# Moving the second row-pair of double 1 to the fast three-product convolution, with the ACT, DVE, Pool and PE schedules of the first two doubles rearranged

A Trainium2 kernel in raw Bass, reviewed for correctness before it was run.

## The reference

~~~python
import numpy as np
import jax
import jax.numpy as jnp
def _softmax(x, axis=-1):
    return jax.nn.softmax(x, axis=axis)
def _gelu(x):
    return jax.nn.gelu(x, approximate=True)
def _silu(x):
    return jax.nn.silu(x)
def _sigmoid(x):
    return jax.nn.sigmoid(x)
def _layernorm(x, axis=-1, eps=1e-05):
    m = jnp.mean(x, axis=axis, keepdims=True)
    v = jnp.var(x, axis=axis, keepdims=True)
    return (x - m) / jnp.sqrt(v + eps)
def _scatter_add(tgt, idx, src, axis=0):
    return tgt.at[idx].add(src)
def _segment_sum(src, seg, n):
    return jax.ops.segment_sum(src, seg, n)
kernel_name = 'mk_adaln_ffn_d1_seqx_r4_aed725'
def setup_inputs(seed: int=0):
    np.random.seed(seed)
    _w = jnp.asarray
    def _rec_inputs():
        import jax
        import jax.numpy as jnp
        _rk = jax.random.key(seed)
        x = -0.000125 + 0.9999 * jax.random.normal(jax.random.fold_in(_rk, 1), (32, 64, 1024), jnp.float32)
        _lenS = 64 - jax.random.randint(jax.random.fold_in(_rk, 7), (32,), 0, max(1, 64 // 4) + 1, jnp.int32)
        _lenS2 = 64 - jax.random.randint(jax.random.fold_in(_rk, 8), (32,), 0, max(1, 64 // 4) + 1, jnp.int32)
        cond_128 = 0.0061147 + 1.02565 * jax.random.normal(jax.random.fold_in(_rk, 11), (32, 128), jnp.float32)
        fside_S_0 = -0.022604 + 0.987366 * jax.random.normal(jax.random.fold_in(_rk, 12), (64,), jnp.float32)
        return (x, cond_128, fside_S_0)
    x, cond_128, fside_S_0 = _rec_inputs()
    def _L0_cond_setup():
        import jax, jax.numpy as jnp
        import numpy as np
        from jax import lax
        N, C_IN, L = (32, 64, 1024)
        C_OUT, K, GROUPS = (64, 9, 4)
        C_DIM, PAD, STRIDE = (128, 4, 1)
        key = jax.random.key(seed)
        k1, k2, k3, k4, k5 = jax.random.split(key, 5)
        x = jax.random.normal(k1, (N, C_IN, L), dtype=jnp.float32)
        c = jax.random.normal(k2, (N, C_DIM), dtype=jnp.float32)
        weight = jax.random.normal(k3, (C_OUT, C_IN // GROUPS, K), dtype=jnp.float32)
        c_weight = jax.random.normal(k4, (C_OUT, C_DIM), dtype=jnp.float32)
        bias = jax.random.normal(k5, (C_OUT,), dtype=jnp.float32)
        return {'x': x, 'c': c, 'weight': weight, 'c_weight': c_weight, 'bias': bias}
    _L0_cond_all = _L0_cond_setup()
    _L0_cond_in = {k: v for k, v in _L0_cond_all.items() if k in ('weight', 'c_weight')}
    del _L0_cond_all
    def _L0_ffn_setup():
        import jax, jax.numpy as jnp
        import numpy as np
        import math
        IN_DIM = 1024
        FEATURES = 1024
        BATCH, SEQ = (8, 512)
        key = jax.random.key(seed)
        kx, kk = jax.random.split(key)
        x = jax.random.normal(kx, (BATCH, SEQ, IN_DIM), dtype=jnp.float32)
        kernel = jax.random.randint(kk, (IN_DIM, FEATURES), 0, 2) > 0
        scale = jnp.asarray(1.0 / math.sqrt(IN_DIM), dtype=jnp.float32)
        return {'x': x, 'kernel': kernel, 'scale': scale}
    _L0_ffn_all = _L0_ffn_setup()
    _L0_ffn_in = {k: v for k, v in _L0_ffn_all.items() if k in ('kernel', 'scale')}
    del _L0_ffn_all
    return {'x': x, 'cond_128': cond_128, 'fside_S_0': fside_S_0, 'L0_cond_weight': _L0_cond_in['weight'], 'L0_cond_c_weight': _L0_cond_in['c_weight'], 'L0_ffn_kernel': _L0_ffn_in['kernel'], 'L0_ffn_scale': _L0_ffn_in['scale']}
def reference(x, cond_128, fside_S_0, L0_cond_weight, L0_cond_c_weight, L0_ffn_kernel, L0_ffn_scale):
    import jax
    import jax.numpy as jnp
    def _L0_cond_ref(x, c, weight, c_weight, bias):
        import jax, jax.numpy as jnp
        import numpy as np
        from jax import lax
        N, C_IN, L = (32, 64, 1024)
        C_OUT, K, GROUPS = (64, 9, 4)
        C_DIM, PAD, STRIDE = (128, 4, 1)
        out = lax.conv_general_dilated(x, weight, window_strides=(STRIDE,), padding=[(PAD, PAD)], dimension_numbers=('NCH', 'OIH', 'NCH'), feature_group_count=GROUPS)
        ctx = jnp.einsum('nd,od->no', c, c_weight)
        out = out + ctx[:, :, None] + bias[None, :, None]
        return out
    def _L0_ffn_ref(x, kernel, scale):
        import jax, jax.numpy as jnp
        import numpy as np
        import math
        IN_DIM = 1024
        FEATURES = 1024
        BATCH, SEQ = (8, 512)
        w = kernel.astype(x.dtype) * 2.0 - 1.0
        return scale * jnp.einsum('bsi,if->bsf', x, w)
    x = x + _L0_ffn_ref(_L0_cond_ref(x, cond_128, L0_cond_weight, L0_cond_c_weight, fside_S_0), L0_ffn_kernel, L0_ffn_scale)
    return x
_drawn_inputs = setup_inputs
def setup_inputs(seed=0):
    import zlib
    import numpy as np
    out = dict(_drawn_inputs(seed))
    spreads = {}
    factors = {}
    for name, (base, spread) in spreads.items():
        noise = np.random.default_rng([zlib.crc32(name.encode()), seed]).standard_normal(out[name].shape)
        drawn = base * np.exp(spread * noise) if base else spread * noise
        out[name] = jnp.asarray(drawn.astype(out[name].dtype))
    for name, factor in factors.items():
        out[name] = (out[name] * factor).astype(out[name].dtype)
    return out
~~~

## The kernel before

This version passed the check below.

Parts that the change does not touch are left out, as marked.

~~~python
import concourse.bass as bass
from concourse import mybir
from contextlib import ExitStack
F32 = mybir.dt.float32
F32R = mybir.dt.float32r
ALU = mybir.AluOpType
ACT = mybir.ActivationFunctionType
P = 128
N, C, L = 32, 64, 1024
TAPS, PAD, GROUPS = 9, 4, 4
CG = C // GROUPS
B = P // CG
M = L // B
K = M // 2
PITCH = 136
BLK_PITCH = 136
PAIRS = N * C // P
DOUBLES = PAIRS // 2
SLOTS = 12
NG = 2 * GROUPS
KH = B // 2
D = 128
BANK = 512
FH = L // BANK
PIECE = BANK // 2
WARM = 14, 2
T = 2 * B
FIRST_BLOCKS = {("ACT", 0): (2, 3), ("SP", 0): (0, 1), ("POOL", 1): (4, 5), ("SP", 1): (6,), ("ACT", 1): (7,)}
FIRST_ORDER = (2, 0, 3, 1), (4, 6, 5, 7)
EARLY = 4
Q_SPLIT = 5
PLAIN = (("A12", "B21", "A"), ("A12", "B22", "B"), ("A22", "B21", "C"), ("A22", "B22", "E"), ("A11", "B11", "A"),
         ("A11", "B12", "B"), ("A21", "B11", "C"), ("A21", "B12", "E"))
FAST_FROM = 1, 2
CONV_AFTER = {5: 0, 6: 1}
PLAIN_SUMS = {"A": (0, 0), "B": (0, 1), "C": (1, 0), "E": (1, 1)}
PLAIN_BANK = {"P2": "B", "P1": "A", "P5": "C"}
PLAIN_DONE = {"A": 5, "B": 6, "C": 7, "E": 8}
OPERANDS = "A11", "A12", "S1", "S2", "S3", "S4", "A22"
SPLITS = {"A": ("A11", "A12"), "S12": ("S1", "S2"), "S34": ("S3", "S4"), "A22": ("A22",)}
SPLIT_OF = {k: of for of, ks in SPLITS.items() for k in ks}
PRODUCTS = "P1", "P2", "P3", "P4", "P5", "P6", "P7"
OPERAND_OF = {"P1": "A11", "P2": "A12", "P3": "S4", "P4": "A22", "P5": "S1", "P6": "S2", "P7": "S3"}
PRODUCT_OF = {operand: name for name, operand in OPERAND_OF.items()}
SIGNS_OF = {"P1": "B11", "P2": "B21", "P3": "B22", "P4": "T4", "P5": "T1", "P6": "T2", "P7": "T3"}
SUMS = {"C11_P2": (0, 0, "B"), "C11_P1": (0, 0, "A"), "C12_A": (0, 1, "A"), "C22_C": (1, 1, "C"),
        "C22_A": (1, 1, "A"), "C12_C": (0, 1, "C"), "C21_A": (1, 0, "A")}
PRODUCT_READ = {"C11_P2": "P2", "C11_P1": "P1", "C12_A": "P6", "C22_C": "P5", "C22_A": "P7", "C12_C": "P3",
                "C21_A": "P4"}
def conv_product_kernel(nc, x, cond, bias, weight, c_weight, w_bool, scale, shift_dram, out):
# ... lines 51 to 53 left out
    with ctx:
        def sb(name, shape, dt=F32):
            return ctx.enter_context(nc.sbuf_tensor(name, shape, dt))
        def ps(name, shape):
            return ctx.enter_context(nc.psum_tensor(name, shape, F32))
        def sem(name):
            return ctx.enter_context(nc.semaphore(name))
# ... lines 61 to 83 left out
        toeplitz = sb("toeplitz", [P, 3, GROUPS, B, CG])
        warm = sb("warm", [P, BANK], mybir.dt.bfloat16)
        cond_nat = sb("cond_nat", [N, D])
        cw_nat = sb("cw_nat", [C, D])
        cond_t = sb("cond_t", [D, N])
        cw_t = sb("cw_t", [D, C])
        bias_rows = sb("bias_rows", [N, C])
        ones = sb("ones", [N, P])
        early_rows = sb("early_rows", [N, EARLY, C])
        act_warm = sb("act_warm", [C, 1])
        shift_rows = sb("shift_rows", [N, C])
        shift_0 = sb("shift_0", [P, 2 * EARLY, C])
        shift = sb("shift", [P, PAIRS, C])
        scale_col = sb("scale_col", [P, 1])
        scale2_col = sb("scale2_col", [P, 1])
        ps_conv = ps("ps_conv", [P, 3, GROUPS, B, CG])
        bank = {k: ps(f"ps_{k}", [P, BANK])[:, :] for k in ("A", "B", "C")}
        ps_toep = ps("ps_toep", [P, 2, B, C])
        ps_last = ps_toep.rearrange("r s u o -> r s (u o)")
        bank["E"] = ps_last[:, 0]
        ps_small = ps_conv[:, 2].rearrange("d g u o -> d (g u o)")
        ps_cond = ps_small[:, 0:N]
        ps_cw = ps_small[:, N:N + C]
# ... lines 107 to 111 left out
        w_in = [sem(f"w_in{half}") for half in range(2)]
        x_first = [sem(f"x_first{j}") for j in range(4)]
        x_in = [sem(f"x_in{s}") for s in range(2)]
        blk_first = [[sem(f"blk_first{r}_{a}") for a in range(NG)] for r in range(2)]
        blk_in = [[sem(f"blk_in{s}_{h}") for h in range(2)] for s in range(2)]
        blk_early = sem("blk_early")
        y_in = [sem(f"y_in{s}") for s in range(2)]
        ident_zero, ident_ok, taps_zero, pads_ok, scale_ok, early_done, early_ok = map(
            sem, ("ident_zero", "ident_ok", "taps_zero", "pads_ok", "scale_ok", "early_done", "early_ok"))
        next_in = sem("next_in")
        exp_ok, toep_done, toep_ok, small_done, small_ok, ctx_done, shift_ok, shift_out = map(
            sem, ("exp_ok", "toep_done", "toep_ok", "small_done", "small_ok", "ctx_done", "shift_ok", "shift_out"))
        both_ok = sem("both_ok")
        sign_ok = {k: sem(f"sign_ok_{k}") for k in signs}
        conv_done = [sem(f"conv_done{r}") for r in range(2)]
        y_ok = sem("y_ok")
        hi_0 = {k: sem(f"hi_0_{k}") for k in ("A11", "A12", "A21", "A22")}
        lo_0 = {k: sem(f"lo_0_{k}") for k in hi_0}
        plain_done, plain_summed = sem("plain_done"), {k: sem(f"plain_summed_{k}") for k in PLAIN_SUMS}
        phase_ok = [sem(f"phase_ok{r}") for r in range(2)]
        dif_ok = [sem(f"dif_ok{r}") for r in range(2)]
        odd_ok = [sem(f"odd_ok{r}") for r in range(2)]
# ... lines 134 to 142 left out
        block = ctx.enter_context(nc.Block())
        def runs(d, ahead):
            return d + ahead // 2 < DOUBLES
        def last(d):
            return d == DOUBLES - 1
        def fast(d, r):
            return d >= FAST_FROM[r]
        def earlier(d, r):
            return max(0, d - FAST_FROM[r])
        def order(d, r):
            return earlier(d, 0) + earlier(d, 1) + (r if fast(d, 0) else 0)
        def line(d, r, lo_, hi_):
            return x_nat[:, (2 * d + r) % SLOTS, lo_:hi_]
        def row(ap, d, r):
# ... lines 157 to 161 left out
        def wait_y(eng, d, r):
            if fast(d, r):
                eng.wait_ge(y_in[r], 16 * 4 * (earlier(d, r) + 1))
            else:
                eng.wait_ge(y_ok, 12)
        def wait_blocks(eng, d, r, h):
            if d == 0:
                for a in FIRST_ORDER[h]:
                    eng.wait_ge(blk_first[r][a], 16)
            elif (d, r, h) == (1, 0, 1):
                eng.wait_ge(blk_early, 16 * GROUPS)
            else:
                eng.wait_ge(blk_in[r][h], 16 * GROUPS * (d - 1 if (r, h) == (0, 1) else d))
        def to_block(eng, r, a, landed):
            i, g = a // GROUPS, a % GROUPS
            eng.dma_start(x_blk[r][:, 2 * g + i, 0:M + 1], x_phase[r][a * CG:(a + 1) * CG, :, 0:M + 1]
                          ).then_inc(landed, 16)
        def first_blocks(eng, of, r):
            eng.wait_ge(phase_ok[r], B)
            for h in range(2):
                for a in FIRST_BLOCKS.get((of, h), ()):
# ... lines 183 to 218 left out
        def _(sp):
            def load(d, r, landed):
                if 2 * d + r >= SLOTS:
                    sp.wait_ge(stored[2 * d + r - SLOTS], 16)
                sp.dma_start(line(d, r, PAD, PAD + L), row(x_pairs, d, r)).then_inc(landed, 16)
            def to_blocks(d, r):
                if fast(d - 1, r):
                    sp.wait_ge(dif_ok[r], 2 * earlier(d, r))
                    sp.wait_ge(odd_ok[r], earlier(d, r))
                else:
                    sp.wait_ge(conv_done[r], 2 * d)
                sp.wait_ge(phase_ok[r], B * (d + 1))
                for a in range(NG):
                    to_block(sp, r, a, blk_in[r][a // GROUPS])
            def store(d, r):
# ... lines 234 to 237 left out
                else:
                    for k, (of, f, b) in SUMS.items():
                        if of == r and not (last(d) and k == "C21_A"):
                            sp.wait_ge(summed[k], d)
                sp.dma_start(row(out_pairs, d, r), line(d, r, PAD, PAD + L)).then_inc(stored[2 * d + r], 16)
            def store_last(d):
                for k in ("C22_C", "C22_A"):
                    sp.wait_ge(summed[k], d)
                sp.dma_start(out_pairs[2 * d + 1][:, BANK:L], line(d, 1, *columns(1))).then_inc(stored[2 * d + 1], 16)
                for piece in range(2):
                    sp.wait_ge(tail_ok, piece + 2)
# ... lines 249 to 274 left out
            sp.wait_ge(conv_done[0], 2)
            sp.wait_ge(phase_ok[0], 2 * B)
            for a in range(GROUPS):
                to_block(sp, 0, a, blk_in[0][0])
# ... lines 279 to 285 left out
        def _(pool):
            pool.dma_start(bias_rows[:, :], bias.to_broadcast([N, C])).then_inc(bias_in, 16)
            nc.gpsimd.memset(ident[:, :], 0.0).then_inc(ident_zero, 1)
            pool.wait_ge(ident_zero, 1)
            nc.gpsimd.affine_select(out=ident[:, :], in_=ident[:, :], compare_op=ALU.not_equal, fill=1.0,
                                    base=0, pattern=[[-1, C]], channel_multiplier=1).then_inc(ident_ok, 1)
            nc.gpsimd.memset(ones[:, :], 1.0).then_inc(ones_ok, 1)
            nc.gpsimd.memset(x_nat[:, :, 0:PAD], 0.0).then_inc(pads_ok, 1)
            nc.gpsimd.memset(x_nat[:, :, PAD + L:PAD + L + PAD], 0.0).then_inc(pads_ok, 1)
            pool.dma_start(scale_col[:, :], scale.to_broadcast([P, 1])).then_inc(scale_in, 16)
            first_blocks(pool, "POOL", 0)
            first_blocks(pool, "POOL", 1)
            shift_by_image = shift_dram.rearrange("a (i j o) -> (a i) j o", i=2, j=PAIRS)
            pool.wait_ge(shift_ok, 1)
            pool.dma_start(shift_by_image.rearrange("i j o -> j i o"), shift_rows[:, :]).then_inc(shift_out, 16)
            pool.wait_ge(x_first[2], 16)
            for h in range(2):
                wait_blocks(pool, 0, 0, h)
            nc.gpsimd.tensor_copy(x_phase[0][:, :, 0:M + 1],
                                  x_nat[:, 2, :].rearrange("r (m q) -> r q m", q=B)).then_inc(phase_ok[0], B)
            pool.wait_ge(conv_done[0], 2)
            pool.wait_ge(phase_ok[0], 2 * B)
            for a in range(GROUPS, NG):
                to_block(pool, 0, a, blk_early)
            pool.wait_ge(shift_out, 16)
            for i in range(2):
                pool.dma_start(shift_0[:, EARLY + i:2 * EARLY:2],
                               shift_by_image[i:i + 1, 2:4].to_broadcast([P, 2, C])).then_inc(next_in, 16)
            for i in range(2):
                pool.dma_start(shift[i * K:(i + 1) * K].rearrange("p j o -> p (j o)"),
                               shift_by_image[i:i + 1].rearrange("i j o -> i (j o)").to_broadcast([K, PAIRS * C])
                               ).then_inc(shift_in, 16)
            def differences(d, r):
                if earlier(d, r):
                    pool.wait_ge(m_done[0], order(d - 1, r) + 1)
                    pool.wait_ge(m_done[2], order(d - 1, r) + 1)
                elif r == 1:
                    for k in ("B11", "B12", "B21", "B22", "T3"):
                        pool.wait_ge(sign_ok[k], KH)
                for h in range(2):
                    wait_blocks(pool, d, r, h)
                if r == 1 and d > 1:
                    pool.wait_ge(s_ok["S4"], d - 1)
                for e in range(2):
                    nc.gpsimd.tensor_tensor(dif[r][:, e], x_blk[r][:, :, e:e + M:2], x_blk[r][:, :, e + 1:e + 1 + M:2][:, :, 0:K],
                                            ALU.subtract).then_inc(dif_ok[r], 1)
            for d in range(1, DOUBLES):
                for r in range(2):
                    if fast(d, r):
                        differences(d, r)
        @block.scalar
        def _(act):
# ... lines 338 to 342 left out
            act.wait_ge(pads_ok, 2)
            act.wait_ge(x_first[0], 16)
            first_phases(nc.scalar.copy, slice(Q_SPLIT, B)).then_inc(phase_ok[0], B - Q_SPLIT)
            first_blocks(act, "ACT", 0)
            act.wait_ge(toep_done, 1)
            toeplitz_of(nc.scalar.copy, 0).then_inc(toep_ok, 1)
            first_blocks(act, "ACT", 1)
            def sign(k):
                rows = 0 if k[1] == "2" else KH
                f = int(k[2]) - 1
                nc.scalar.activation(signs[k][:, :, :], w_bytes[:, rows:rows + KH, f * BANK:(f + 1) * BANK],
                                     ACT.Copy, bias=-0.5, scale=1.0).then_inc(sign_ok[k], KH)
            def to_phases(d, r):
                if d == 1:
                    act.wait_ge(x_first[2 + r], 16)
                else:
                    act.wait_ge(x_in[r], 16 * (d - 1))
                for h in range(2):
                    wait_blocks(act, d - 1, r, h)
                nc.scalar.copy(x_phase[r][:, :, 0:M + 1],
                               line(d, r, 0, PAD + L + PAD).rearrange("r (m q) -> r q m", q=B)).then_inc(phase_ok[r], B)
            def odd_blocks(d, r):
                if earlier(d, r):
                    act.wait_ge(m_done[1], order(d - 1, r) + 1)
                elif r == 1:
                    for k in ("B11", "B12", "B21", "B22", "T3"):
                        act.wait_ge(sign_ok[k], KH)
                for h in range(2):
                    wait_blocks(act, d, r, h)
                nc.scalar.copy(odd[r], x_blk[r][:, :, 1:1 + M:2]).then_inc(odd_ok[r], 1)
            def to_parity(d, r):
                if d == 1:
                    for k in (("A11", "A12") if r == 0 else ("A21", "A22")):
# ... lines 376 to 380 left out
                for p, made in ((0, y_even_ok), (1, y_odd_ok)):
                    act.wait_ge(made, order(d, r) + 1)
                    for i in range(2):
                        act.dma_start(y_sum[r][p::2, i], y_two[r][i * K:(i + 1) * K, p]).then_inc(y_in[r], 16)
            def high_0(k):
                act.wait_ge(y_ok, 3 if k == "A12" else 4 * int(k[1]))
                nc.scalar.copy(images(hi[k]), operand(k)).then_inc(hi_0[k], 1)
            def high_part(k, d):
# ... lines 389 to 396 left out
                else:
                    act.wait_ge(plain_done, {"A": 6, "S12": 1, "S34": 8, "A22": 4}[k])
                nc.scalar.copy(parts(hi_all, k), group(k)).then_inc(hi_ok[k], 1)
            def step(d):
# ... lines 401 to 414 left out
            def first_double():
                act.wait_ge(w_in[0], 16)
                sign("B21")
                sign("B22")
                high_0("A12")
                high_0("A22")
                high_0("A11")
                high_0("A21")
                act.wait_ge(w_in[1], 16)
                sign("B11")
                to_phases(1, 1)
                sign("B12")
                odd_blocks(1, 0)
                to_phases(2, 0)
                to_parity(1, 0)
                to_phases(2, 1)
                high_part("A", 1)
                odd_blocks(2, 0)
                high_part("S12", 1)
            first_double()
            for d in range(1, DOUBLES):
                step(d)
        @block.vector
        def _(dve):
            nc.vector.memset(warm[:, :], 0.0).then_inc(warm_ok, 1)
            nc.vector.memset(taps_exp, 0.0).then_inc(taps_zero, 1)
            dve.wait_ge(pads_ok, 2)
            dve.wait_ge(x_first[0], 16)
            first_phases(nc.vector.tensor_copy, slice(0, Q_SPLIT)).then_inc(phase_ok[0], Q_SPLIT)
            dve.wait_ge(taps_zero, 1)
            dve.wait_ge(taps_in, 16)
            for half in range(2):
                expand_taps(nc.vector.tensor_copy, half * B // 2, (half + 1) * B // 2).then_inc(exp_ok, 1)
            dve.wait_ge(x_first[1], 16)
            nc.vector.tensor_copy(x_phase[1][:, :, 0:M + 1],
                                  x_nat[:, 1, :].rearrange("r (m q) -> r q m", q=B)).then_inc(phase_ok[1], B)
            dve.wait_ge(toep_done, 2)
            toeplitz_of(nc.vector.tensor_copy, 1).then_inc(toep_ok, 1)
            dve.wait_ge(small_done, 2)
            nc.vector.tensor_copy(cond_t[:, :], ps_cond).then_inc(small_ok, 1)
            nc.vector.tensor_copy(cw_t[:, :], ps_cw).then_inc(small_ok, 1)
            dve.wait_ge(ctx_done, 1)
            dve.wait_ge(bias_in, 16)
            nc.vector.tensor_tensor(shift_rows[:, :], ps_ctx, bias_rows[:, :], ALU.add).then_inc(shift_ok, 1)
            dve.wait_ge(shift_ok, 1)
            dve.wait_ge(ident_ok, 1)
# ... lines 461 to 463 left out
            dve.wait_ge(early_done, 1)
            nc.vector.tensor_copy(shift_0[:, 0:EARLY].rearrange("m n o -> m (n o)"), ps_early).then_inc(early_ok, 1)
            def sign_sums(k, left, op, right, u=slice(0, KH)):
                nc.vector.tensor_tensor(signs[k][:, u, :], left, right, op).then_inc(sign_ok[k], u.stop - u.start)
            def plain(k, u=slice(0, KH)):
                return signs[k][:, u, :].bitcast(F32)
            def add_shift(d, r, i):
                dve.wait_ge(conv_done[r], 2 * d + i + 1)
                if i == 0 and d == 0:
                    dve.wait_ge(early_ok, 1)
                elif i == 0:
                    dve.wait_ge(next_in, 32)
                if d == 1 and i == 0:
                    for k in (("A11", "A12") if r == 0 else ("A21", "A22")):
                        dve.wait_ge(lo_0[k], 1)
                pieces = [(slice(0, B), 2)]
                if (d, r, i) == (0, 0, 1):
                    pieces = [(slice(KH, B), 1), (slice(0, KH), 1)]
                for u, halves in pieces:
                    nc.vector.tensor_tensor(
                        y_sum[r][:, i, u].rearrange("m u (g o) -> m g u o", g=GROUPS), part(d, r, i)[:, :, u],
                        shift_0[:, 4 * d + 2 * r + i].rearrange("m (g o) -> m g o", g=GROUPS).unsqueeze(2)
                        .to_broadcast([P, GROUPS, u.stop - u.start, CG]), ALU.add).then_inc(y_ok, halves)
            def low_0(k):
                dve.wait_ge(hi_0[k], 1)
                nc.vector.tensor_tensor(images(lo[k]), operand(k), images(hi[k]).bitcast(F32), ALU.subtract
                                        ).then_inc(lo_0[k], 1)
            def fast_y(d, r):
                n = order(d, r)
                even, uneven = (y_two[r][:, p].rearrange("m u (g o) -> m g u o", g=GROUPS) for p in range(2))
                dve.wait_ge(m_done[1], n + 1)
                dve.wait_ge(shift_in, 32)
                if earlier(d, r):
                    dve.wait_ge(y_in[r], 16 * 4 * earlier(d, r))
                nc.vector.tensor_tensor(uneven, ps_conv[:, 1],
                                        shift[:, 2 * d + r].rearrange("m (g o) -> m g o", g=GROUPS).unsqueeze(2)
                                        .to_broadcast([P, GROUPS, B, CG]), ALU.add).then_inc(mid_ok, 1)
                dve.wait_ge(mid_ok, n + 1)
                dve.wait_ge(m_done[0], n + 1)
                nc.vector.tensor_tensor(even, ps_conv[:, 0], uneven, ALU.add).then_inc(y_even_ok, 1)
                dve.wait_ge(m_done[2], n + 1)
                nc.vector.tensor_tensor(uneven, uneven, ps_conv[:, 2], ALU.subtract).then_inc(y_odd_ok, 1)
            def combine(k, d):
                left, op, right = {"S1": ("A21", ALU.add, "A22"), "S2": ("S1", ALU.subtract, "A11"),
                                   "S3": ("A11", ALU.subtract, "A21"), "S4": ("A12", ALU.subtract, "S2")}[k]
                if d == 1:
                    dve.wait_ge(toep_done, 2)
                if k in ("S1", "S3"):
                    for r in range(2):
                        wait_y(dve, d, r)
                if d > 1:
                    dve.wait_ge(lo_ok[SPLIT_OF[k]], d - 1)
                for part in (left, right):
                    if part in s_ok:
                        dve.wait_ge(s_ok[part], d)
                nc.vector.tensor_tensor(operand(k), operand(left), operand(right), op).then_inc(s_ok[k], 1)
            def low_part(k, d):
                dve.wait_ge(hi_ok[k], d)
                if d > 1:
                    for part in SPLITS[k]:
                        dve.wait_ge(done[PRODUCT_OF[part]], d - 1)
                else:
                    dve.wait_ge(plain_done, {"A": 6, "S12": 1, "S34": 8, "A22": 4}[k])
                nc.vector.tensor_tensor(parts(lo_all, k), group(k), parts(hi_all, k).bitcast(F32), ALU.subtract
                                        ).then_inc(lo_ok[k], 1)
            def sum_up(k, d):
                r, f, b = SUMS[k]
                dve.wait_ge(done[PRODUCT_READ[k]], d)
# ... lines 532 to 535 left out
                nc.vector.scalar_tensor_tensor(there, bank[b], scale2_col[:, :], there,
                                               ALU.mult, ALU.add).then_inc(summed[k], 1)
            def finish_last(d):
                dve.wait_ge(done["P7"], d)
                there = line(d, 1, *columns(0))
                nc.vector.scalar_tensor_tensor(there, bank["A"], scale2_col[:, :], there,
                                               ALU.mult, ALU.add).then_inc(tail_ok, 1)
                dve.wait_ge(tail_ok, 1)
                for piece in range(2):
# ... lines 545 to 547 left out
                    nc.vector.scalar_tensor_tensor(there, ps_last[:, piece, 0:PIECE], scale2_col[:, :], there,
                                                   ALU.mult, ALU.add).then_inc(tail_ok, 1)
            def plain_sum(b):
                r, f = PLAIN_SUMS[b]
                dve.wait_ge(plain_done, PLAIN_DONE[b])
# ... lines 553 to 555 left out
            def first_double():
                add_shift(0, 0, 0)
                add_shift(0, 0, 1)
                low_0("A12")
                add_shift(0, 1, 0)
                add_shift(0, 1, 1)
                dve.wait_ge(scale_in, 16)
                nc.vector.tensor_scalar(scale2_col[:, :], scale_col[:, :], 2.0, 0.0, ALU.mult, ALU.add
                                        ).then_inc(scale_ok, 1)
                low_0("A22")
                low_0("A11")
                low_0("A21")
                dve.wait_ge(toep_ok, 2)
                nc.vector.tensor_tensor(toeplitz[:, 2], toeplitz[:, 0], toeplitz[:, 1], ALU.add).then_inc(both_ok, 1)
                for half in range(2):
                    dve.wait_ge(w_in[half], 16)
                sign_sums("T3", w_bytes[:, 0:KH, BANK:L], ALU.subtract, w_bytes[:, KH:B, BANK:L])
                dve.wait_ge(sign_ok["T3"], KH)
                dve.wait_ge(sign_ok["B11"], KH)
                sign_sums("T2", plain("T3"), ALU.add, plain("B11"))
                dve.wait_ge(scale_ok, 1)
                plain_sum("A")
                fast_y(1, 0)
                plain_sum("B")
                dve.wait_ge(sign_ok["T2"], KH)
                dve.wait_ge(sign_ok["B22"], KH)
                sign_sums("T1", plain("B22"), ALU.subtract, plain("T2"))
                plain_sum("C")
                add_shift(1, 1, 0)
                add_shift(1, 1, 1)
                low_part("A", 1)
                for k in s_sum:
                    combine(k, 1)
                low_part("S12", 1)
            def last_signs(u):
                dve.wait_ge(sign_ok["B21"], KH)
                dve.wait_ge(plain_done, len(PLAIN))
                sign_sums("T4", plain("B21", u), ALU.subtract, plain("T2", u), u)
            def step(d):
                if d > 1:
                    sum_up("C21_A", d - 1)
                    combine("S3", d)
                    low_part("S12", d)
                    combine("S4", d)
                if d > 1:
                    sum_up("C11_P2", d)
                    sum_up("C11_P1", d)
                if runs(d, 2):
                    fast_y(d + 1, 0)
                if d == 1:
                    sum_up("C11_P2", d)
                    sum_up("C11_P1", d)
                low_part("A22", d)
                if runs(d, 2):
                    fast_y(d + 1, 1)
                if d == 1:
                    plain_sum("E")
                    last_signs(slice(0, KH // 2))
                if last(d):
                    low_part("S34", d)
                    for k in ("C22_C", "C12_A", "C12_C", "C22_A"):
                        sum_up(k, d)
                    finish_last(d)
                else:
                    sum_up("C12_A", d)
                    low_part("S34", d)
                    sum_up("C22_C", d)
                    if d == 1:
                        last_signs(slice(KH // 2, KH))
                    sum_up("C22_A", d)
                    low_part("A", d + 1)
                    combine("S1", d + 1)
                    sum_up("C12_C", d)
                    combine("S2", d + 1)
            first_double()
            for d in range(1, DOUBLES):
                step(d)
        @block.tensor
        def _(pe):
            def keep_busy(count):
                for _ in range(count):
                    nc.tensor.matmul(bank["A"], warm[:, 0:P], warm[:, :], start=True, stop=True)
            pe.wait_ge(warm_ok, 1)
            keep_busy(WARM[0])
            pe.wait_ge(ident_ok, 1)
            pe.wait_ge(exp_ok, 1)
            for s in range(2):
                for u in range(B):
                    if (s, u) == (0, B // 2):
                        pe.wait_ge(exp_ok, 2)
                    now = nc.tensor.transpose(ps_toep[:, s, u], taps_exp[:, B * s + u].rearrange("o c q -> o (c q)"),
                                              ident[:, :])
                now.then_inc(toep_done, 1)
            pe.wait_ge(small_in, 32)
            nc.tensor.transpose(ps_cond, cond_nat[:, :], ident[0:N, 0:N]).then_inc(small_done, 1)
            nc.tensor.transpose(ps_cw, cw_nat[:, :], ident[:, :]).then_inc(small_done, 1)
            keep_busy(WARM[1])
            def contexts():
                pe.wait_ge(small_ok, 2)
                nc.tensor.matmul(ps_ctx, cond_t[:, :], cw_t[:, :], start=True, stop=True).then_inc(ctx_done, 1)
            def early_shift():
                pe.wait_ge(ones_ok, 1)
                pe.wait_ge(rows_ok, 1)
                nc.tensor.matmul(ps_early, ones[:, :], early_rows[:, :, :].rearrange("k n o -> k (n o)"),
                                 start=True, stop=True).then_inc(early_done, 1)
            def conv(d, r):
                for h in range(2):
                    if d > 0:
                        wait_blocks(pe, d, r, h)
                    if (d, r, h) == (0, 1, 1):
                        pe.wait_ge(y_ok, 2)
                    if d == 1:
                        pe.wait_ge((mid_ok, y_even_ok)[h], 1)
                    for a in FIRST_ORDER[h]:
                        g = a - h * GROUPS
                        if d == 0:
                            pe.wait_ge(blk_first[r][a], 16)
                        for s in range(2):
                            now = nc.tensor.matmul(part(d, r, h)[:, g].rearrange("m u o -> m (u o)"),
                                                   x_blk[r][:, 2 * g + h, s:s + M],
                                                   toeplitz[:, s, g].rearrange("r u o -> r (u o)"),
                                                   start=(s == 0), stop=(s == 1))
                        if (d, r, h, a) == (0, 0, 0, FIRST_ORDER[0][0]):
                            contexts()
                        if (d, r, h, a) == (0, 0, 1, FIRST_ORDER[1][0]):
                            early_shift()
                    now.then_inc(conv_done[r], 1)
            def fast_conv(d, r):
                n = order(d, r)
                if n == 0:
                    pe.wait_ge(y_ok, 8)
                    pe.wait_ge(both_ok, 1)
                if n == 1:
                    pe.wait_ge(y_ok, 12)
                for m, taps, read in ((1, 2, mid_ok), (0, 0, y_even_ok), (2, 1, y_odd_ok)):
                    if n:
                        pe.wait_ge(read, n)
                    if m == 1:
                        pe.wait_ge(odd_ok[r], earlier(d, r) + 1)
                    else:
                        pe.wait_ge(dif_ok[r], 2 * earlier(d, r) + (1 if m == 0 else 2))
                    for g in range(GROUPS):
                        both = slice(2 * g, 2 * g + 2)
                        of = odd[r][:, both] if m == 1 else dif[r][:, m // 2, both]
                        now = nc.tensor.matmul(ps_conv[:, m, g].rearrange("m u o -> m (u o)"),
                                               of.rearrange("r b k -> r (b k)"),
                                               toeplitz[:, taps, g].rearrange("r u o -> r (u o)"), start=True, stop=True)
                    now.then_inc(m_done[m], 1)
            def product(k, d, dest, start, stop, free=None, before=0, c=0, signal=None):
                of = OPERAND_OF[k]
                pe.wait_ge(hi_ok[SPLIT_OF[of]], d)
                if free and (before or d > 1):
                    pe.wait_ge(summed[free], d - 1 + before)
                if d == 1 and k in PLAIN_BANK:
                    pe.wait_ge(plain_summed[PLAIN_BANK[k]], 1)
                if d == 1:
                    pe.wait_ge(sign_ok[SIGNS_OF[k]], KH)
                for part in (hi, lo):
                    if part is lo:
                        pe.wait_ge(lo_ok[SPLIT_OF[of]], d)
                    for u in range(KH):
                        now = nc.tensor.matmul(dest, part[of][:, u, :],
# ... lines 718 to 721 left out
            def first_double():
                for n, (of, k, b) in enumerate(PLAIN):
                    pe.wait_ge(hi_0[of], 1)
                    pe.wait_ge(sign_ok[k], KH)
                    opens = n < 4
                    for part in (hi, lo):
                        if part is lo:
                            pe.wait_ge(lo_0[of], 1)
                        for u in range(KH):
                            now = nc.tensor.matmul(bank[b], part[of][:, u, :], signs[k][:, KH - 1 - u, :],
                                                   start=opens and u == 0 and part is hi,
                                                   stop=not opens and u == KH - 1 and part is lo, skip_group_check=True)
                    now.then_inc(plain_done, 1)
                    if n in CONV_AFTER:
                        (fast_conv if fast(1, CONV_AFTER[n]) else conv)(1, CONV_AFTER[n])
            def step(d):
                product("P2", d, bank["B"], True, True, "C11_P2")
                product("P1", d, bank["A"], True, False, "C21_A")
                if runs(d, 2):
                    fast_conv(d + 1, 0)
                    fast_conv(d + 1, 1)
                if last(d):
                    product("P5", d, bank["C"], True, False, "C12_C")
                    product("P6", d, bank["A"], False, False, "C11_P1", 1)
                    product("P3", d, bank["C"], False, True, "C22_C", 1)
                    product("P7", d, bank["A"], False, False, "C12_A", 1)
# ... lines 748 to 752 left out
                if last(d):
                    pe.wait_ge(plain_summed["E"], 1)
                    for piece in range(2):
                        product("P4", d, ps_last[:, piece, 0:PIECE], True, True, None, 0, piece * PIECE, tail_done)
                else:
                    product("P4", d, bank["A"], False, True, "C22_A", 1)
            pe.wait_ge(toep_ok, 2)
            conv(0, 0)
            conv(0, 1)
# ... lines 762 to 765 left out
def kernel(x, cond_128, fside_S_0, L0_cond_weight, L0_cond_c_weight, L0_ffn_kernel, L0_ffn_scale):
# ... lines 767 to 779 left out
    args = [nc.dram_tensor(name, a.shape, mybir.dt.from_np(a.dtype), kind="ExternalInput").ap()
            for name, a in arrays.items()]
    shift_dram = nc.dram_tensor("shift_dram", (1, N * C), F32, kind="Internal").ap()
    out = nc.dram_tensor("out", (N, C, L), F32, kind="ExternalOutput").ap()
# ... lines 784 to 787 left out
~~~

## The change

With `FAST_FROM = 1, 1`, both halves of double 1 use the three-product convolution, so the slow `conv(1, 1)`, its `add_shift` calls, the late part of `shift_0` and `next_in` are removed. DVE takes over the phase copy of line (1, 1), and ACT gains `odd_blocks(1, 1)` and `to_parity(1, 1)`. `fast_y` is split into parts so that in step 1 the sums S1 and S2 sit between its even and odd halves. `plain_sum("E")` and T4 move forward, and `C11_P1` is summed first in step 1 so that bank A is free sooner for P6.

~~~diff
--- before.py
+++ after.py
@@ -30,9 +30,9 @@
 EARLY = 4
 Q_SPLIT = 5
 PLAIN = (("A12", "B21", "A"), ("A12", "B22", "B"), ("A22", "B21", "C"), ("A22", "B22", "E"), ("A11", "B11", "A"),
          ("A11", "B12", "B"), ("A21", "B11", "C"), ("A21", "B12", "E"))
-FAST_FROM = 1, 2
+FAST_FROM = 1, 1
 CONV_AFTER = {5: 0, 6: 1}
 PLAIN_SUMS = {"A": (0, 0), "B": (0, 1), "C": (1, 0), "E": (1, 1)}
 PLAIN_BANK = {"P2": "B", "P1": "A", "P5": "C"}
 PLAIN_DONE = {"A": 5, "B": 6, "C": 7, "E": 8}
@@ -91,9 +91,9 @@
         ones = sb("ones", [N, P])
         early_rows = sb("early_rows", [N, EARLY, C])
         act_warm = sb("act_warm", [C, 1])
         shift_rows = sb("shift_rows", [N, C])
-        shift_0 = sb("shift_0", [P, 2 * EARLY, C])
+        shift_0 = sb("shift_0", [P, EARLY, C])
         shift = sb("shift", [P, PAIRS, C])
         scale_col = sb("scale_col", [P, 1])
         scale2_col = sb("scale2_col", [P, 1])
         ps_conv = ps("ps_conv", [P, 3, GROUPS, B, CG])
@@ -117,9 +117,8 @@
         blk_early = sem("blk_early")
         y_in = [sem(f"y_in{s}") for s in range(2)]
         ident_zero, ident_ok, taps_zero, pads_ok, scale_ok, early_done, early_ok = map(
             sem, ("ident_zero", "ident_ok", "taps_zero", "pads_ok", "scale_ok", "early_done", "early_ok"))
-        next_in = sem("next_in")
         exp_ok, toep_done, toep_ok, small_done, small_ok, ctx_done, shift_ok, shift_out = map(
             sem, ("exp_ok", "toep_done", "toep_ok", "small_done", "small_ok", "ctx_done", "shift_ok", "shift_out"))
         both_ok = sem("both_ok")
         sign_ok = {k: sem(f"sign_ok_{k}") for k in signs}
@@ -308,11 +307,8 @@
             for a in range(GROUPS, NG):
                 to_block(pool, 0, a, blk_early)
             pool.wait_ge(shift_out, 16)
             for i in range(2):
-                pool.dma_start(shift_0[:, EARLY + i:2 * EARLY:2],
-                               shift_by_image[i:i + 1, 2:4].to_broadcast([P, 2, C])).then_inc(next_in, 16)
-            for i in range(2):
                 pool.dma_start(shift[i * K:(i + 1) * K].rearrange("p j o -> p (j o)"),
                                shift_by_image[i:i + 1].rearrange("i j o -> i (j o)").to_broadcast([K, PAIRS * C])
                                ).then_inc(shift_in, 16)
             def differences(d, r):
@@ -323,9 +319,9 @@
                     for k in ("B11", "B12", "B21", "B22", "T3"):
                         pool.wait_ge(sign_ok[k], KH)
                 for h in range(2):
                     wait_blocks(pool, d, r, h)
-                if r == 1 and d > 1:
+                if r == 1 and d > 2:
                     pool.wait_ge(s_ok["S4"], d - 1)
                 for e in range(2):
                     nc.gpsimd.tensor_tensor(dif[r][:, e], x_blk[r][:, :, e:e + M:2], x_blk[r][:, :, e + 1:e + 1 + M:2][:, :, 0:K],
                                             ALU.subtract).then_inc(dif_ok[r], 1)
@@ -421,15 +417,16 @@
                 high_0("A11")
                 high_0("A21")
                 act.wait_ge(w_in[1], 16)
                 sign("B11")
-                to_phases(1, 1)
                 sign("B12")
                 odd_blocks(1, 0)
                 to_phases(2, 0)
+                odd_blocks(1, 1)
                 to_parity(1, 0)
                 to_phases(2, 1)
                 high_part("A", 1)
+                to_parity(1, 1)
                 odd_blocks(2, 0)
                 high_part("S12", 1)
             first_double()
             for d in range(1, DOUBLES):
@@ -470,10 +467,8 @@
             def add_shift(d, r, i):
                 dve.wait_ge(conv_done[r], 2 * d + i + 1)
                 if i == 0 and d == 0:
                     dve.wait_ge(early_ok, 1)
-                elif i == 0:
-                    dve.wait_ge(next_in, 32)
                 if d == 1 and i == 0:
                     for k in (("A11", "A12") if r == 0 else ("A21", "A22")):
                         dve.wait_ge(lo_0[k], 1)
                 pieces = [(slice(0, B), 2)]
@@ -487,23 +482,26 @@
             def low_0(k):
                 dve.wait_ge(hi_0[k], 1)
                 nc.vector.tensor_tensor(images(lo[k]), operand(k), images(hi[k]).bitcast(F32), ALU.subtract
                                         ).then_inc(lo_0[k], 1)
-            def fast_y(d, r):
+            def fast_y(d, r, made=("mid", "even", "odd")):
                 n = order(d, r)
                 even, uneven = (y_two[r][:, p].rearrange("m u (g o) -> m g u o", g=GROUPS) for p in range(2))
-                dve.wait_ge(m_done[1], n + 1)
-                dve.wait_ge(shift_in, 32)
-                if earlier(d, r):
-                    dve.wait_ge(y_in[r], 16 * 4 * earlier(d, r))
-                nc.vector.tensor_tensor(uneven, ps_conv[:, 1],
-                                        shift[:, 2 * d + r].rearrange("m (g o) -> m g o", g=GROUPS).unsqueeze(2)
-                                        .to_broadcast([P, GROUPS, B, CG]), ALU.add).then_inc(mid_ok, 1)
+                if "mid" in made:
+                    dve.wait_ge(m_done[1], n + 1)
+                    dve.wait_ge(shift_in, 32)
+                    if earlier(d, r):
+                        dve.wait_ge(y_in[r], 16 * 4 * earlier(d, r))
+                    nc.vector.tensor_tensor(uneven, ps_conv[:, 1],
+                                            shift[:, 2 * d + r].rearrange("m (g o) -> m g o", g=GROUPS).unsqueeze(2)
+                                            .to_broadcast([P, GROUPS, B, CG]), ALU.add).then_inc(mid_ok, 1)
                 dve.wait_ge(mid_ok, n + 1)
-                dve.wait_ge(m_done[0], n + 1)
-                nc.vector.tensor_tensor(even, ps_conv[:, 0], uneven, ALU.add).then_inc(y_even_ok, 1)
-                dve.wait_ge(m_done[2], n + 1)
-                nc.vector.tensor_tensor(uneven, uneven, ps_conv[:, 2], ALU.subtract).then_inc(y_odd_ok, 1)
+                if "even" in made:
+                    dve.wait_ge(m_done[0], n + 1)
+                    nc.vector.tensor_tensor(even, ps_conv[:, 0], uneven, ALU.add).then_inc(y_even_ok, 1)
+                if "odd" in made:
+                    dve.wait_ge(m_done[2], n + 1)
+                    nc.vector.tensor_tensor(uneven, uneven, ps_conv[:, 2], ALU.subtract).then_inc(y_odd_ok, 1)
             def combine(k, d):
                 left, op, right = {"S1": ("A21", ALU.add, "A22"), "S2": ("S1", ALU.subtract, "A11"),
                                    "S3": ("A11", ALU.subtract, "A21"), "S4": ("A12", ALU.subtract, "S2")}[k]
                 if d == 1:
@@ -564,8 +562,14 @@
                                         ).then_inc(scale_ok, 1)
                 low_0("A22")
                 low_0("A11")
                 low_0("A21")
+                dve.wait_ge(x_first[3], 16)
+                for h in range(2):
+                    wait_blocks(dve, 0, 1, h)
+                nc.vector.tensor_copy(x_phase[1][:, :, 0:M + 1],
+                                      line(1, 1, 0, PAD + L + PAD).rearrange("r (m q) -> r q m", q=B)
+                                      ).then_inc(phase_ok[1], B)
                 dve.wait_ge(toep_ok, 2)
                 nc.vector.tensor_tensor(toeplitz[:, 2], toeplitz[:, 0], toeplitz[:, 1], ALU.add).then_inc(both_ok, 1)
                 for half in range(2):
                     dve.wait_ge(w_in[half], 16)
@@ -579,39 +583,38 @@
                 plain_sum("B")
                 dve.wait_ge(sign_ok["T2"], KH)
                 dve.wait_ge(sign_ok["B22"], KH)
                 sign_sums("T1", plain("B22"), ALU.subtract, plain("T2"))
+                fast_y(1, 1)
                 plain_sum("C")
-                add_shift(1, 1, 0)
-                add_shift(1, 1, 1)
                 low_part("A", 1)
-                for k in s_sum:
-                    combine(k, 1)
-                low_part("S12", 1)
-            def last_signs(u):
+                plain_sum("E")
                 dve.wait_ge(sign_ok["B21"], KH)
                 dve.wait_ge(plain_done, len(PLAIN))
-                sign_sums("T4", plain("B21", u), ALU.subtract, plain("T2", u), u)
+                sign_sums("T4", plain("B21"), ALU.subtract, plain("T2"))
             def step(d):
                 if d > 1:
                     sum_up("C21_A", d - 1)
                     combine("S3", d)
                     low_part("S12", d)
                     combine("S4", d)
-                if d > 1:
                     sum_up("C11_P2", d)
                     sum_up("C11_P1", d)
-                if runs(d, 2):
-                    fast_y(d + 1, 0)
-                if d == 1:
-                    sum_up("C11_P2", d)
-                    sum_up("C11_P1", d)
+                    if runs(d, 2):
+                        fast_y(d + 1, 0)
+                else:
+                    fast_y(2, 0, ("mid", "even"))
+                    combine("S1", 1)
+                    combine("S2", 1)
+                    fast_y(2, 0, ("odd",))
+                    low_part("S12", 1)
+                    combine("S3", 1)
+                    combine("S4", 1)
+                    sum_up("C11_P1", 1)
+                    sum_up("C11_P2", 1)
                 low_part("A22", d)
                 if runs(d, 2):
                     fast_y(d + 1, 1)
-                if d == 1:
-                    plain_sum("E")
-                    last_signs(slice(0, KH // 2))
                 if last(d):
                     low_part("S34", d)
                     for k in ("C22_C", "C12_A", "C12_C", "C22_A"):
                         sum_up(k, d)
@@ -619,10 +622,8 @@
                 else:
                     sum_up("C12_A", d)
                     low_part("S34", d)
                     sum_up("C22_C", d)
-                    if d == 1:
-                        last_signs(slice(KH // 2, KH))
                     sum_up("C22_A", d)
                     low_part("A", d + 1)
                     combine("S1", d + 1)
                     sum_up("C12_C", d)
@@ -663,10 +664,8 @@
                     if d > 0:
                         wait_blocks(pe, d, r, h)
                     if (d, r, h) == (0, 1, 1):
                         pe.wait_ge(y_ok, 2)
-                    if d == 1:
-                        pe.wait_ge((mid_ok, y_even_ok)[h], 1)
                     for a in FIRST_ORDER[h]:
                         g = a - h * GROUPS
                         if d == 0:
                             pe.wait_ge(blk_first[r][a], 16)
@@ -684,10 +683,8 @@
                 n = order(d, r)
                 if n == 0:
                     pe.wait_ge(y_ok, 8)
                     pe.wait_ge(both_ok, 1)
-                if n == 1:
-                    pe.wait_ge(y_ok, 12)
                 for m, taps, read in ((1, 2, mid_ok), (0, 0, y_even_ok), (2, 1, y_odd_ok)):
                     if n:
                         pe.wait_ge(read, n)
                     if m == 1:
@@ -732,9 +729,9 @@
                                                    start=opens and u == 0 and part is hi,
                                                    stop=not opens and u == KH - 1 and part is lo, skip_group_check=True)
                     now.then_inc(plain_done, 1)
                     if n in CONV_AFTER:
-                        (fast_conv if fast(1, CONV_AFTER[n]) else conv)(1, CONV_AFTER[n])
+                        fast_conv(1, CONV_AFTER[n])
             def step(d):
                 product("P2", d, bank["B"], True, True, "C11_P2")
                 product("P1", d, bank["A"], True, False, "C21_A")
                 if runs(d, 2):
~~~

## The check

The check is the build for the chip, then a run in the instruction-level simulator with its race detector on. The run must end, and the outputs must be finite and agree with the reference within bounds. The ways it can end:

A. it passes
B. a data race: two accesses to the same memory (SBUF, PSUM or DRAM) that nothing orders, a PSUM bank conflict among them
C. a semaphore race: a wait that different increments can meet, or an increment or clear that is not ordered with a wait and can change what the wait sees
D. deadlock or hang: instructions wait on each other for ever, whether the build finds the cycle, the simulator stops, or the run times out
E. NaN or inf turns up in an output or on the way
F. wrong values: finite, but they differ from the reference by more than the check allows
G. a read of memory that was never written or still holds another tile's data, or an access out of bounds
H. the build refuses the kernel: no space, an operand or instruction that the hardware rules do not allow, or a check of the builder such as low-precision accumulation
I. the chip stops the program with an error

## The review, before the run

**Counts after the change.** `order` gives (1,0)=0, (1,1)=1, (2,0)=2, (2,1)=3, which is the order in which PE issues `fast_conv`. `fast_conv(1, 1)` waits for `mid_ok`, `y_even_ok` and `y_odd_ok` at 1. All three come from `fast_y(1, 0)`, which DVE runs after `plain_sum("A")` (`plain_done` 5). The dropped `y_ok` 12 is no longer needed. The maximum of `y_ok` is now 8, and the only visible 12 is in the slow branch of `wait_y`, which d=1 no longer takes.

**x_phase[1].** DVE writes it for d=1 after `x_first[3]` and all eight `blk_first[1]`. SP's `to_blocks(1, 1)` needs `phase_ok[1]` at 16 and `conv_done[1]` at 2. ACT's `to_phases(2, 1)` waits for `blk_in[1]` at 64, so the mixed DVE and ACT increments of `phase_ok[1]` are ordered. Safe.

**x_blk[1], dif[1], odd[1].** `to_blocks(2, 1)` now waits for `dif_ok[1]` 2 and `odd_ok[1]` 1. Pool's rewrite of `dif[1]` at d=2 waits for `m_done[0]` and `m_done[2]` at 2. ACT's rewrite of `odd[1]` waits for `m_done[1]` at 2. The first use waits for the four B signs and T3, which covers the readers of `w_bytes`. The relaxed `d > 2` on S4 looks like pacing only, because S4 does not read `dif`.

**y_two[1], y_sum[1].** `to_parity(1, 1)` adds 64 to `y_in[1]`. `wait_y(1, 1)` asks for 64, and `fast_y(2, 1)` asks for 64 before reusing `y_two[1]`. Safe.

**shift.** `shift_0` is indexed 0 to 3 only. (1,1) reads `shift[:, 3]` behind `shift_in` 32. Safe.

**T4.** `sign_sums` adds KH=4 at once, after `plain_done` 8 and B21. PE's wait for KH is met.

**y_sum[0] at d=2.** S3(1) and S4(1) now run after `fast_y(2, 0)`. `to_parity(2, 0)` must therefore wait for `s_ok` itself and not lean on `y_odd_ok`. Those waits are in lines left out, so a small race risk remains.

**Cross-engine order in step 1.** `fast_y(2, 0)` needs `fast_conv(2, 0)`, which needs P2 and P1 (`hi_ok["A"]`, `lo_ok["A"]`), `odd_blocks(2, 0)` and `differences(2, 0)`. None of these needs a later DVE instruction. `high_part("S12", 1)` needs S1 and S2, which follow only the even half. No cycle here.

**Least trusted: the swapped pair** `sum_up("C11_P1", 1)` then `sum_up("C11_P2", 1)`. In `SUMS` both are (0, 0), so both read and rewrite `line(1, 0, *columns(0))`.

The VectorE page of the Trainium skill says a read after a write on the same engine is not made safe by program order. The kernel waits on its own semaphore in such places (`dve.wait_ge(mid_ok, n + 1)`, `dve.wait_ge(tail_ok, 1)`). `done["P1"]` and `done["P2"]` do not order the two sums. `sum_up` must therefore hold a wait of the second sum of a place on the first, in the four lines left out.

In the old code each pair always ran in the dictionary's order: C11_P2 before C11_P1, C12_A before C12_C, C22_C before C22_A. The likely form is a fixed wait of C11_P1 on `summed["C11_P2"]` at d, and the diff does not touch `sum_up`.

With that form, at d=1 DVE stops at `summed["C11_P2"] >= 1`, whose first increment is the next `sum_up` in DVE's own queue. PE then stops at P6, whose `free` is `C11_P1` with `before` 1, and ACT and SP stop behind them. A wait that follows issue order would save it. If no wait covers the new order, the pair is a race instead.

Numerics: the fast path is the one the later doubles already use.

Chances: A 0.38, B 0.07, C 0.02, D 0.48, E 0.01, F 0.01, G 0.01, H 0.01, I 0.01.

Forecast: D

## The result

The version deadlocked.

~~~text
DeadlockException: Deadlock detected!
simulate(): machine quiescent with 9 timeline(s) still parked — deadlock:
  core 0 I-140: parked on SemWait { wait: SyncWait { sync_type: semaphore, id: 211, ant_name: Some("summed_C11_P2"), wait_mode: sem_ge_imm, wait_value: Some(1), wait_reg: None }, receive_overhead_ns: 0 }
  core 0 I-1644: parked on SemWait { wait: SyncWait { sync_type: semaphore, id: 212, ant_name: Some("summed_C11_P1"), wait_mode: sem_ge_imm, wait_value: Some(1), wait_reg: None }, receive_overhead_ns: 12 }
  core 0 I-393: parked on SemWait { wait: SyncWait { sync_type: semaphore, id: 195, ant_name: Some("ok_S4"), wait_mode: sem_ge_imm, wait_value: Some(2), wait_reg: None }, receive_overhead_ns: 35 }
  core 0 I-394: parked on DeviceAcquire { device: Engine { engine: Pool, component: WAIT_STAGE }, role: OTHER, parts: DeviceParts { mask: 65535, mode: 0 } }
  core 0 I-397: parked on DeviceAcquire { device: Engine { engine: Pool, component: WAIT_STAGE }, role: OTHER, parts: DeviceParts { mask: 65535, mode: 0 } }
  core 0 I-558: parked on SemWait { wait: SyncWait { sync_type: semaphore, id: 203, ant_name: Some("lo_ok_A22"), wait_mode: sem_ge_imm, wait_value: Some(1), wait_reg: None }, receive_overhead_ns: 4 }
  core 0 I-962: parked on SemWait { wait: SyncWait { sync_type: semaphore, id: 211, ant_name: Some("summed_C11_P2"), wait_mode: sem_ge_imm, wait_value: Some(1), wait_reg: None }, receive_overhead_ns: 7 }
  core 0 I-964: parked on DeviceAcquire { device: Engine { engine: DVE, component: WAIT_STAGE }, role: OTHER, parts: DeviceParts { mask: 65535, mode: 0 } }
  core 0 I-966: parked on DeviceAcquire { device: Engine { engine: DVE, component: WAIT_STAGE }, role: OTHER, parts: DeviceParts { mask: 65535, mode: 0 } }
  Core 0: DVE waits for an instruction of its own.
  Core 0: DVE is stuck at I-962 (TensorScalarPtr, kernel.py:534): summed_C11_P2 (Sem211) is 0 and must be >= 1. DVE I-964 (TensorScalarPtr, kernel.py:534) would add 1, but comes 1 instruction after this wait, on the same engine; 6 more instructions would add to it.
  Core 0: PE is stuck at I-1644 (EventSemaphore, just before kernel.py:714): summed_C11_P1 (Sem212) is 0 and must be >= 1. DVE I-962 (TensorScalarPtr, kernel.py:534) would add 1, but DVE is stuck at it; 6 more instructions would add to it.
  Core 0: SP is stuck at I-140 (EventSemaphore, just before kernel.py:241): summed_C11_P2 (Sem211) is 0 and must be >= 1. DVE I-964 (TensorScalarPtr, kernel.py:534) would add 1, but comes 1 instruction after I-962, where DVE is stuck; 6 more instructions would add to it.
[cut]
~~~

## The repair

A later version passed the same check. Against the failing version:

~~~diff
--- before.py
+++ after.py
@@ -603,20 +603,20 @@
                         fast_y(d + 1, 0)
                 else:
                     fast_y(2, 0, ("mid", "even"))
                     combine("S1", 1)
                     combine("S2", 1)
                     fast_y(2, 0, ("odd",))
                     low_part("S12", 1)
                     combine("S3", 1)
                     combine("S4", 1)
+                    sum_up("C11_P2", 1)
                     sum_up("C11_P1", 1)
-                    sum_up("C11_P2", 1)
                 low_part("A22", d)
                 if runs(d, 2):
                     fast_y(d + 1, 1)
                 if last(d):
                     low_part("S34", d)
                     for k in ("C22_C", "C12_A", "C12_C", "C22_A"):
                         sum_up(k, d)
                     finish_last(d)
                 else:
~~~

## Why

**The fault.** `step(1)` on DVE now issues the two sums of one place in the reverse order:

`sum_up("C11_P1", 1)`
`sum_up("C11_P2", 1)`

In `SUMS` both keys are (0, 0), so each call reads and rewrites the same columns of the same line. `sum_up` keeps such a pair apart with a semaphore. The text of that wait lies in lines left out, but the tool shows it. I-962 (`kernel.py:534`, the multiply-add of `sum_up`) needs `summed_C11_P2` at 1 and would itself add to `summed_C11_P1`.

I-962 is therefore `sum_up("C11_P1", 1)`. It is the first of seven such sums. `DOUBLES` is 8, so d runs from 1 to 7, and the message counts "6 more instructions" besides it.

**Order on the engine.** The waiter, I-962, comes first in DVE's program. The holder, I-964, which would add to `summed_C11_P2`, is `sum_up("C11_P2", 1)` on the next line. DVE executes in order, so I-964 never starts. The tool says the same: "DVE waits for an instruction of its own."

**The engines behind it.**
- PE stops at I-1644 on `summed_C11_P1` at 1. In `product` that is `d - 1 + before` with d = 1 and `before` = 1. The visible call with this `free` is P6. The call in the branch for d = 1 is left out, so P6 is inferred.
- SP stops at I-140 on `summed_C11_P2` at 1, just before the output DMA of `store`. With d = 1 this is the first wait of its `SUMS` loop for r = 0.
- I-393 needs `ok_S4` at 2. This fits Pool's `pool.wait_ge(s_ok["S4"], d - 1)` with d = 3. The increment comes from `combine("S4", 2)`, in DVE's `step(2)`.
- I-558 needs `lo_ok_A22` at 1, which `low_part("A22", 1)` would give just after the two sums. ACT is the only engine of the five not otherwise placed, so this is probably its wait.

**The earlier version.** There the pair ran as C11_P2 and then C11_P1 at every d, so the wait was always met. The change reversed the order at d = 1 only and left `sum_up` as it was.

**The repair.** It moves `sum_up("C11_P2", 1)` back in front of `sum_up("C11_P1", 1)` and changes nothing else. I-962's counterpart then waits for an instruction that precedes it, and PE and SP follow. This cures the cause and does not silence the check, because the wait stays in force. The VectorE page of the Trainium skill reports that program order does not protect a read after a write on the same engine. Deleting the wait would therefore have traded the deadlock for a race (not run).

The rest of the change is not at fault: `FAST_FROM`, the DVE phase copy, the split `fast_y`, the earlier T4 and `plain_sum("E")`, and the looser Pool wait on S4. All of it stands in the version that passed.

**Not settled.** The exact wording of the wait in `sum_up` is not shown. A wait that follows issue order at d = 1 would also allow the new sequence (not run). The speed of the two orders is not shown.

## On a chip

The kernel would hang on a chip as well: by the PSUM page of the Trainium skill VectorE's queue is strict FIFO, so the second sum could never pass the first, and the page on debugging hangs lists unsatisfiable semaphore waits as a cause. No chip run is shown.

## The review in hindsight

The forecast was right, and for the right cause. The deciding step was to notice that C11_P2 and C11_P1 are both (0, 0) in `SUMS`, so that some wait must join them. The review then took the old issue order together with the unchanged `sum_up` to infer a fixed wait of C11_P1 on `summed["C11_P2"]`. The tool's I-962 and I-964 confirm that wait at d = 1.

The account of the followers was incomplete. "ACT and SP stop behind them" omits Pool, which the tool also shows parked. For SP it holds through DVE: SP waits directly on DVE's `summed_C11_P2`, as the visible line `sp.wait_ge(summed[k], d)` in `store` lets one expect.

The doubt about `to_parity(2, 0)` and `s_ok` came to nothing. The repaired version keeps that order and passed with the race detector on.

## What to carry to other kernels

When a change reorders calls to a helper on one engine, list each semaphore the helper waits on and each it increments, and check that every increment a wait needs from the same queue still precedes that wait. Two updates of one place in memory normally carry such a wait, so calls that look interchangeable in arithmetic may not be interchangeable in order. An in-order engine that waits for an increment which nothing but its own later instructions can give stops for ever, and it takes with it every engine that needs a result it has yet to produce.
